# A change to a kernel

A Trainium2 kernel in Tile for eight cores. Each change is traced through the code before it is run; then its result is given, and at the end why.

## The inputs

From the reference program:

~~~python
kernel_name = 'mk_adaln_d1_jaxref_r4_297c4b'
~~~

The reference program's inputs, by name, type and shape, before any split over the cores:

~~~text
L0_attn_hidden_states: bfloat16 [2, 2048, 256]
L0_attn_ln_gamma: bfloat16 [256]
L0_attn_ln_beta: bfloat16 [256]
L0_attn_W_qkv: bfloat16 [768, 256]
L0_attn_b_qkv: bfloat16 [768]
L0_attn_W_out: bfloat16 [256, 256]
L0_attn_b_out: bfloat16 [256]
L0_ffn_gate_w: bfloat16 [8, 256]
L0_ffn_gate_b: bfloat16 [8]
L0_ffn_w1: bfloat16 [8, 256, 256]
L0_ffn_b1: bfloat16 [8, 256]
L0_ffn_w2: bfloat16 [8, 256, 256]
L0_ffn_b2: bfloat16 [8, 256]
L0_ffn_w3: bfloat16 [8, 256, 256]
L0_ffn_b3: bfloat16 [8, 256]
L0_c: bfloat16 [2, 256]
L0_wmod: bfloat16 [256, 1536]
~~~

## The kernel

This version passes the check below.

~~~python
import numpy as np
import concourse.bass as bass
import concourse.tile as tile
from concourse import mybir
from concourse.libnrt import (
    PhysicalAddress,
    get_dma_mask_from_physical,
    logical_to_physical_core_id,
)
from concourse.masks import make_identity
F32 = mybir.dt.float32
BF = mybir.dt.bfloat16
U32 = mybir.dt.uint32
ALU = mybir.AluOpType
ACTF = mybir.ActivationFunctionType
ET = mybir.EngineType
EPS = 1e-5
VW = 17
SLOT = 1024 + 4 * 16 * VW
BLOCKS = [(0, 0, 128), (1, 0, 128), (2, 0, 128), (3, 0, 64), (3, 64, 64)]
TORD = (0, 2, 1, 3)
RATE = 0.58
def input_shard_spec():
    return {
        "L0_attn_hidden_states": ("core_a", ("core_b", "hbm"), None),
        "L0_c": ("core_a", None),
    }
def _phys(arm, r):
    chip = arm.logical - arm.logical % 8
    return logical_to_physical_core_id(chip + r, arm.node_id_4, trn_type="TRN2")
def _engines(mask, n, taken=0):
    mine = [e for e in range(16) if (mask & ~taken) >> e & 1][:n]
    assert len(mine) == n
    return sum(1 << e for e in mine)
def kernel(tc, ins, outs):
    nc = tc.nc
    V, S, P, T = nc.vector, nc.scalar, nc.gpsimd, nc.tensor
    g = lambda n: ins["L0_" + n]
    x_d, c_d, wmod_d = g("attn_hidden_states"), g("c"), g("wmod")
    out_d = outs[0]
    nb = len(BLOCKS)
    with (
        tc.sbuf_pool(name="sb", bufs=1) as sb,
        tc.sbuf_pool(name="wk", bufs=2) as wk,
        tc.psum_pool(name="ps", bufs=1) as ps,
    ):
        rot = [6, 7]
        def bank(k, shape, dt=F32, name="bk"):
            return ps.tile(shape, dt, offset=2048 * k, name=name)
        def otile(shape, dt=F32):
            rot.append(rot.pop(0))
            return bank(rot[-1], shape, dt, "o")
        res = sb.tile([128, 4, 256], BF, name="res")
        gbuf = sb.tile([128, 4, 8, 256], BF, name="gbuf")
        rslow = sb.tile([128, 4, 256], BF, name="rslow")
        gslow = sb.tile([128, 4, 8, 256], BF, name="gslow")
        rall = sb.tile([128, 4, 17], F32, name="rall")
        flag = sb.tile([128, 2], BF, name="flag")
        gflag = sb.tile([128, 8, 2], BF, name="gflag")
        ok = sb.tile([1, 1], mybir.dt.int32, name="ok")
        cc = sb.tile([128, 2], BF, name="cc")
        nc.scalar.dma_start(out=cc[:], in_=c_d[0].rearrange("(c p) -> p c", p=128))
        xt = sb.tile([128, 4, 256], BF, name="xt")
        xv = x_d[0].rearrange("(t p) f -> p t f", p=128)
        nc.sync.dma_start(out=xt[:, 0:2], in_=xv[:, 0:2])
        wm = sb.tile([128, 2, 512], BF, name="wm")
        wm2 = sb.tile([128, 2, 1024], BF, name="wm2")
        wmv = wmod_d[:, :].rearrange("(c p) n -> p c n", p=128)
        nc.sync.dma_start(out=wm[:], in_=wmv[:, :, 0:512])
        nc.sync.dma_start(out=xt[:, 2:4], in_=xv[:, 2:4])
        wqkv = sb.tile([128, 6, 256], BF, name="wqkv")
        nc.sync.dma_start(out=wqkv[:], in_=g("attn_W_qkv")[:, :].rearrange("(n p) f -> p n f", p=128))
        pcol = sb.tile([128, 10], BF, name="pcol")
        nc.sync.dma_start(out=pcol[:, 0:2], in_=g("attn_ln_gamma")[:].rearrange("(c p) -> p c", p=128))
        nc.sync.dma_start(out=pcol[:, 2:4], in_=g("attn_ln_beta")[:].rearrange("(c p) -> p c", p=128))
        nc.sync.dma_start(out=pcol[:, 4:10], in_=g("attn_b_qkv")[:].rearrange("(c p) -> p c", p=128))
        tab = np.zeros((128, 14), np.float32)
        par = (np.arange(128) // 16) % 2
        tab[:, 0] = 0.25 * (par == 0)
        tab[:, 1] = 0.25 * (par == 1)
        tab[:, 2:10] = np.arange(8)
        for r in range(4):
            tab[32 * r : 32 * r + 32, 10 + r] = 1.0
        tab_d = nc.inline_tensor(tab)
        ct = sb.tile([128, 14], F32, name="ct")
        nc.sync.dma_start(ct[:], tab_d[:])
        nc.sync.dma_start(out=wm2[:], in_=wmv[:, :, 512:1536])
        wo = sb.tile([128, 2, 256], BF, name="wo")
        nc.sync.dma_start(out=wo[:], in_=g("attn_W_out")[:, :].rearrange("(n p) f -> p n f", p=128))
        rows = sb.tile([24, 256], BF, name="rows")
        nc.sync.dma_start(out=rows[0:8, :], in_=g("ffn_gate_w")[:, :])
        nc.sync.dma_start(out=rows[8:16, :], in_=g("ffn_b1")[:, :])
        nc.sync.dma_start(out=rows[16:24, :], in_=g("ffn_b2")[:, :])
        bo = sb.tile([128, 256], BF, name="bo")
        nc.sync.dma_start(out=bo[:], in_=g("attn_b_out")[:].partition_broadcast(128))
        gateb = sb.tile([128, 8], BF, name="gateb")
        nc.sync.dma_start(out=gateb[:], in_=g("ffn_gate_b")[:].partition_broadcast(128))
        brow = sb.tile([128, 2, 2, 128], BF, name="brow")
        nc.gpsimd.memset(brow[:], 0.0)
        for l, nm in enumerate(("ffn_b1", "ffn_b2")):
            for o in range(2):
                nc.sync.dma_start(out=brow[4 * o : 4 * o + 4, l],
                                  in_=g(nm)[:, o * 128 : o * 128 + 128].rearrange("(p j) f -> j p f", p=2))
        b3 = sb.tile([8, 256], BF, name="b3")
        nc.sync.dma_start(out=b3[:], in_=g("ffn_b3")[:, :])
        w1 = sb.tile([128, 8, 2, 256], BF, name="w1")
        w2 = sb.tile([128, 8, 2, 256], BF, name="w2")
        w3 = sb.tile([128, 8, 2, 256], BF, name="w3")
        order = tc.manual_schedule(engines={ET.PE, ET.Activation, ET.DVE, ET.Pool})
        order.__enter__()
        warm = sb.tile([128, 1], F32, name="warm")
        V.memset(warm[:], 0.0)
        S.activation(warm[:], warm[:], ACTF.Exp)
        negsel = sb.tile([128, 16], F32, name="negsel")
        nhalf = sb.tile([128, 4], F32, name="nhalf")
        V.memset(nhalf[:], -0.5)
        idb = sb.tile([128, 128], BF, name="idb")
        make_identity(nc, idb[:])
        kv0 = sb.tile([128, SLOT], BF, name="kv0")
        kvr = [sb.tile([128, SLOT], BF, name=f"kvr{d}") for d in range(3)]
        def vslot(t):
            return t[:, 1024:SLOT].rearrange("p (t h e) -> p t h e", t=4, h=16)
        P.memset(vslot(kv0)[:, :, :, 16:17], 1.0)
        idf = sb.tile([128, 128], F32, name="idf")
        make_identity(nc, idf[:])
        def rstd(dst, var, sl=slice(0, 128)):
            n = dst.shape[1]
            P.tensor_scalar(dst, var, EPS, None, op0=ALU.add)
            P.tensor_tensor(dst, dst, nhalf[sl, 0:n], op=ALU.pow)
        mv = sb.tile([128, 4, 2], F32, name="mv")
        rs = sb.tile([128, 4], F32, name="rs")
        def ln_stats(dst_mv, src):
            st = wk.tile([128, 6], F32, name="st", bufs=4)
            V.bn_stats(out=st[:], in_=src)
            V.bn_aggr(out=dst_mv, in_=st[:])
        for t in range(2):
            ln_stats(mv[:, t, :], xt[:, t, :])
        rstd(rs[:, 0:2], mv[:, 0:2, 1])
        nm1 = sb.tile([128, 1], F32, name="nm1")
        P.tensor_scalar(nm1[:], mv[:, 1, 0:1], rs[:, 1:2], -1.0, op0=ALU.mult, op1=ALU.mult)
        ex = sb.tile([128, 2], F32, name="ex")
        S.activation(ex[:], cc[:], ACTF.Exp, scale=-1.0)
        V.tensor_scalar(ex[:], ex[:], 1.0, None, op0=ALU.add)
        V.reciprocal(ex[:], ex[:])
        sbc = sb.tile([128, 2, 2, 128], BF, name="sbc")
        V.tensor_tensor(sbc[:, 0], ex[:].unsqueeze(2).to_broadcast([128, 2, 128]),
                        cc[:].unsqueeze(2).to_broadcast([128, 2, 128]), op=ALU.mult)
        shi = sbc[:, 0, :, 0]
        for t in range(2, 4):
            ln_stats(mv[:, t, :], xt[:, t, :])
        rstd(rs[:, 2:4], mv[:, 2:4, 1])
        colsa = sb.tile([128, 10], F32, name="colsa")
        V.tensor_copy(colsa[:], pcol[:])
        sa = sb.tile([128, 256], F32, name="sa")
        c1 = sb.tile([128, 256], F32, name="c1")
        pms = [bank(6, [128, 256], name="pm"), bank(7, [128, 256], name="pm")]
        for half in (1, 0):
            for k in range(2):
                T.matmul(pms[half][:], lhsT=sbc[:, 0, k, :], rhs=wm[:, k, half * 256 : half * 256 + 256], start=k == 0, stop=k == 1)
        n1 = sb.tile([128, 256], F32, name="n1")
        S.activation(n1[:], xt[:, 1, :], ACTF.Identity, bias=nm1[:], scale=rs[:, 1:2])
        V.tensor_scalar(c1[:], pms[1][:], 1.0, None, op0=ALU.add)
        S.copy(sa[:], pms[0][:])
        wT = sb.tile([128, 2, 768], BF, name="wT")
        wTr = sb.tile([128, 2, 512], BF, name="wTr")
        pw = [bank(c, [128, 768], BF, "pw") for c in range(2)]
        for c in range(2):
            for n in range(6):
                T.transpose(pw[c][:, n * 128 : n * 128 + 128], wqkv[:, n, c * 128 : c * 128 + 128], idb[:])
        for c in range(2):
            S.activation(wT[:, c, :], pw[c][:], ACTF.Copy, scale=colsa[:, c : c + 1])
        for c in range(2):
            S.copy(wTr[:, c, 0:256], pw[c][:, 0:256])
        h = sb.tile([128, 4, 256], F32, name="h")
        ys = sb.tile([128, 4, 256], BF, name="ys")
        xnT = sb.tile([128, 2, 4, 128], BF, name="xnT")
        qp = sb.tile([128, 2, 4, 2, 128], BF, name="qp")
        qz = [sb.tile([128, 4, 2, 2, 128], BF, name=f"qz{t}") for t in range(4)]
        bqc = sb.tile([128, 2], F32, name="bqc")
        mv2s, rs2s, nm2s = {}, {}, {}
        def stats(t):
            tmp = wk.tile([128, 256], F32, name="tmp")
            V.scalar_tensor_tensor(tmp[:], xt[:, t, :], mv[:, t, 0:1], c1[:], op0=ALU.subtract, op1=ALU.mult)
            V.scalar_tensor_tensor(h[:, t, :], tmp[:], rs[:, t : t + 1], sa[:], op0=ALU.mult, op1=ALU.add)
        def stats2(t):
            mv2s[t] = mv2 = wk.tile([128, 2], F32, name="mv2", bufs=4)
            rs2s[t] = rs2 = wk.tile([128, 1], F32, name="rs2", bufs=4)
            nm2s[t] = nm2 = wk.tile([128, 1], F32, name="nm2", bufs=4)
            ln_stats(mv2[:], h[:, t, :])
            V.tensor_scalar(rs2[:], mv2[:, 1:2], EPS, None, op0=ALU.add)
            P.tensor_tensor(rs2[:], rs2[:], nhalf[:, 0:1], op=ALU.pow)
            if t < 3:
                P.tensor_scalar(nm2[:], mv2[:, 0:1], rs2[:], -1.0, op0=ALU.mult, op1=ALU.mult)
        def norm2(t):
            if t < 3:
                S.activation(ys[:, t, :], h[:, t, :], ACTF.Identity, bias=nm2s[t][:], scale=rs2s[t][:])
            else:
                V.tensor_scalar(ys[:, t, :], h[:, t, :], mv2s[t][:, 0:1], rs2s[t][:], op0=ALU.subtract, op1=ALU.mult)
        turned = {}
        def turn(t):
            turned[t] = pt = bank(2 if t == 0 else 7, [128, 256], BF, "pt")
            for c in range(2):
                T.transpose(pt[:, c * 128 : c * 128 + 128], ys[:, t, c * 128 : c * 128 + 128], idb[:])
        def x_evac(t):
            V.tensor_copy(xnT[:, :, t, :], turned[t][:].rearrange("p (c q) -> p c q", c=2))
        def q_mm(t, pq):
            for n in range(2):
                for c in range(2):
                    T.matmul(pq[:, n * 128 : n * 128 + 128], lhsT=wT[:, c, n * 128 : n * 128 + 128],
                             rhs=xnT[:, c, t, :], start=c == 0, stop=c == 1)
        def q_evac(t, pq):
            for n in range(2):
                V.scalar_tensor_tensor(
                    qp[:, n, t], pq[:, n * 128 : n * 128 + 128].unsqueeze(1).to_broadcast([128, 2, 128]),
                    bqc[:, n : n + 1], ct[:, 0:2].unsqueeze(2).to_broadcast([128, 2, 128]),
                    op0=ALU.add, op1=ALU.mult)
        pkvs = {}
        def proj(t):
            if t == 0:
                pkvs["q"] = pq = bank(4, [128, 256], name="pq")
                q_mm(0, pq[:])
            if t == 0:
                pk, pv = bank(3, [128, 256], name="pk")[:], bank(5, [128, 256], name="pv")[:]
            else:
                pkv = bank((0, 5, 6, 6)[t], [128, 512], name="pkv")
                pk, pv = pkv[:, 0:256], pkv[:, 256:512]
            pkvs[t] = pk, pv
            for n in range(2):
                for c in range(2):
                    T.matmul(pk[:, n * 128 : n * 128 + 128], lhsT=wT[:, c, 256 + n * 128 : 384 + n * 128],
                             rhs=xnT[:, c, t, :], start=c == 0, stop=c == 1)
            for c in range(2):
                T.matmul(pv, lhsT=xnT[:, c, t, :], rhs=wT[:, c, 512:768], start=c == 0, stop=c == 1)
        def k_evac(t):
            (S.copy if t == 0 else V.tensor_copy)(kv0[:, 0:1024].rearrange("p (n q) -> p n q", n=2)[:, :, t * 128 : t * 128 + 128],
                          pkvs[t][0].rearrange("p (n q) -> p n q", n=2))
        def v_evac(t):
            (S.copy if t < 1 else V.tensor_copy)(
                vslot(kv0)[:, t, :, 0:16], pkvs[t][1].rearrange("p (h d) -> p h d", h=16))
        cctx = tc.collective(replica_groups=[list(range(8))], shared_outs=[k[:] for k in kvr] + [gbuf[:], gslow[:], gflag[:]], sems=5 + nb)
        cx = cctx.__enter__()
        def send():
            for arm in tc.SwitchCoreId([ET.Pool]):
                me = arm.logical % 8
                taken = 0
                for d in range(1, 4):
                    ph = _phys(arm, me ^ d)
                    m = _engines(get_dma_mask_from_physical(arm.pa.phys, ph), 5, taken)
                    taken |= m
                    pa = PhysicalAddress.from_phys(ph)
                    cx.remote_dma_fused([bass.RemoteDMATransfer(
                        dma_engine_mask=m, srcs=[kv0[:]],
                        dsts=[bass.Dst(kvr[d - 1][:], rid=pa.rid, pnc=pa.pnc, write_sem=cx.sems[d - 1].sem)])])
            for d in range(3):
                cx.wait_inc(cx.sems[d], 5, acquire=[kvr[d][:]])
        def slot(kt):
            return kv0[:] if kt < 4 else kvr[kt // 4 - 1][:]
        def kslot(n, kt):
            j = TORD[kt % 4]
            return slot(kt)[:, n * 512 + j * 128 : n * 512 + j * 128 + 128]
        cols = sb.tile([128, 2, 24], F32, name="cols")
        ga = sb.tile([128, 256], F32, name="ga")
        gb = sb.tile([128, 256], F32, name="gb")
        gbb = sb.tile([128, 256], BF, name="gbb")
        modc = sb.tile([128, 4], F32, name="modc")
        woT = sb.tile([128, 2, 256], BF, name="woT")
        boe = sb.tile([128, 256], F32, name="boe")
        base = sb.tile([128, 4, 256], F32, name="base")
        wtmp = sb.tile([128, 4, 2, 2, 32], BF, name="wtmp")
        ind = sb.tile([128, 8, 64], BF, name="ind")
        ones = sb.tile([128, 128], BF, name="ones")
        def setup():
            for w, nm in ((w1, "ffn_w1"), (w2, "ffn_w2"), (w3, "ffn_w3")):
                P.tensor_copy(w[0:1, 0, 0, 0:1], kvr[0][0:1, 0:1])
                nc.sync.dma_start(out=w[:], in_=g(nm)[:, :, :].rearrange("e (c p) o -> p e c o", p=128))
            sf = sb.tile([128, 2], F32, name="sf")
            V.tensor_tensor(sf[:], ex[:], cc[:], op=ALU.mult)
            V.tensor_tensor(sbc[:, 1], sf[:].unsqueeze(2).to_broadcast([128, 2, 128]), sbc[:, 0], op=ALU.subtract)
            for t in range(4):
                if t:
                    pq = otile([128, 256])
                    q_mm(t, pq[:])
                    q_evac(t, pq[:])
                    yield 0.8, -9
                for r in range(4):
                    V.tensor_scalar(qz[t][:, r], qp[:, :, t], ct[:, 10 + r : 11 + r], None, op0=ALU.mult)
                spread.add(t)
                yield 0.8, -9
            pm2 = otile([128, 2, 256])
            for i, off in enumerate((0, 768)):
                for k in range(4):
                    T.matmul(pm2[:, i], lhsT=sbc[:, k // 2, k % 2, :], rhs=wm2[:, k % 2, off : off + 256], start=k == 0, stop=k == 3)
            src = wk.tile([128, 2, 256], F32, name="gsrc", bufs=1)
            V.tensor_copy(src[:], pm2[:])
            sg = wk.tile([128, 2, 256], F32, name="sg", bufs=1)
            V.tensor_scalar(sg[:], src[:], 0.0, 2.0, op0=ALU.is_ge, op1=ALU.mult)
            V.tensor_scalar(sg[:], sg[:], -1.0, None, op0=ALU.add)
            V.scalar_tensor_tensor(src[:], src[:], -1.0, src[:], op0=ALU.mult, op1=ALU.max)
            for i, dst in enumerate((ga, gb)):
                V.scalar_tensor_tensor(dst[:], src[:, i], 0.25, sg[:, i], op0=ALU.max, op1=ALU.mult)
            yield 1.2, 0.3
            pv = otile([128, 2, 256], BF)
            for c in range(2):
                for n in range(2):
                    T.transpose(pv[:, c, n * 128 : n * 128 + 128], wqkv[:, 4 + n, c * 128 : c * 128 + 128], idb[:])
            V.tensor_copy(wTr[:, :, 256:512], pv[:])
            yield 1.2, 0.3
            woN = sb.tile([128, 2, 256], BF, name="woN")
            pw = otile([128, 2, 256], BF)
            for c in range(2):
                for n in range(2):
                    T.transpose(pw[:, c, n * 128 : n * 128 + 128], wo[:, n, c * 128 : c * 128 + 128], idb[:])
            V.tensor_copy(woN[:], pw[:])
            for i in range(4):
                V.tensor_copy(wtmp[:, i], wo[:, i % 2, :].rearrange("o (t r e) -> o r t e", t=2, r=4)[:, 2 * (i // 2) : 2 * (i // 2) + 2])
            yield 1.2, 0.3
            pbv = otile([128, 2])
            for n in range(2):
                for c in range(2):
                    T.matmul(pbv[:, n : n + 1], lhsT=wTr[:, c, 256 + n * 128 : 384 + n * 128], rhs=pcol[:, 2 + c : 3 + c],
                             start=c == 0, stop=c == 1)
            bvc = sb.tile([128, 2], F32, name="bvc")
            V.tensor_tensor(bvc[:], pbv[:], colsa[:, 8:10], op=ALU.add)
            bvb = sb.tile([128, 2, 128], BF, name="bvb")
            V.tensor_copy(bvb[:], bvc[:].unsqueeze(2).to_broadcast([128, 2, 128]))
            yield 0.6, -9
            pb = otile([128, 256])
            for c in range(2):
                T.matmul(pb[:], lhsT=bvb[:, c, :], rhs=woN[:, c, :], start=c == 0, stop=c == 1)
            V.tensor_tensor(boe[:], pb[:], bo[:], op=ALU.add)
            for t in range(4):
                P.tensor_tensor(base[:, t, :], h[:, t, :], boe[:], op=ALU.add)
                P.tensor_tensor(base[:, t, :], base[:, t, :], ga[:], op=ALU.mult)
                P.tensor_tensor(base[:, t, :], base[:, t, :], xt[:, t, :], op=ALU.add)
            yield 0.6, -9
            pw = otile([128, 2, 256], BF)
            for c in range(2):
                for n in range(2):
                    T.transpose(pw[:, c, n * 128 : n * 128 + 128], wtmp[:, 2 * c + n].rearrange("p a b c -> p (a b c)"), idb[:])
            V.tensor_tensor(woT[:], pw[:], ga[:].unsqueeze(1).to_broadcast([128, 2, 256]), op=ALU.mult)
            yield 0.6, -9
            pt = otile([128, 2, 24], BF)
            for c in range(2):
                T.transpose(pt[:, c, :], rows[:, c * 128 : c * 128 + 128], idb[0:24, 0:24])
            V.tensor_copy(cols[:], pt[:])
            yield 0.6, -9
            pc = otile([128, 4])
            for j in range(4):
                off = 256 + 128 * j
                for k in range(2):
                    T.matmul(pc[:, j : j + 1], lhsT=wm2[:, k, off : off + 128], rhs=shi[:, k : k + 1], start=k == 0, stop=k == 1)
            V.tensor_copy(modc[:, 0:2], pc[:, 0:2])
            V.tensor_scalar(modc[:, 2:4], pc[:, 2:4], 1.0, None, op0=ALU.add)
            V.tensor_copy(gbb[:], gb[:])
            V.tensor_copy(ind[:], idb[:, 0:8].unsqueeze(2).to_broadcast([128, 8, 64]))
            V.memset(ones[:], 1.0)
            V.tensor_tensor(b3[:], b3[:], gbb[0:8], op=ALU.mult)
            yield 0.6, -9
            for e in range(8):
                V.tensor_tensor(w3[:, e], w3[:, e], gbb[:].unsqueeze(1).to_broadcast([128, 2, 256]), op=ALU.mult)
                yield 0.6, -9
        sent = []
        def flush_out(b):
            blk, p0, nq = BLOCKS[b]
            od = out_d[:, :, :].rearrange("a (r b p) f -> b p (a r) f", r=4, p=128)
            nc.sync.dma_start(out=od[blk][p0 : p0 + nq], in_=gbuf[p0 : p0 + nq, blk])
        tail = []
        def finish(b):
            if slow:
                return
            blk, p0, nq = BLOCKS[b]
            sl = slice(p0, p0 + nq)
            sent.append(cx.remote_dma_broadcast_einops(
                gbuf[sl, blk], res[sl, blk, :], remote_sem=cx.sems[3 + b], repeat="R p f -> S p R f"))
            if b:
                flush_out(b - 1)
            cx.wait_inc(cx.sems[3 + b], sent[b], acquire=[gbuf[sl, blk]])
        slow = []
        def guard():
            cl = wk.tile([128, 68], F32, name="cl", bufs=1)
            flat = rall[:].rearrange("p a b -> p (a b)")
            c2 = wk.tile([128, 68], F32, name="c2", bufs=1)
            P.tensor_scalar(cl[:], flat, 1e-33, None, op0=ALU.is_ge)
            P.tensor_scalar(c2[:], flat, 1e30, None, op0=ALU.is_le)
            P.tensor_tensor(c2[:], cl[:], c2[:], op=ALU.mult)
            return c2
        def guard2(c2):
            V.tensor_reduce(flag[:, 0:1], c2[:], axis=mybir.AxisListType.X, op=ALU.min)
            P.tensor_copy(flag[:, 1:2], flag[:, 0:1])
            fsent = cx.remote_dma_broadcast_einops(
                gflag[:], flag[:], remote_sem=cx.sems[3 + nb], repeat="R p f -> S p R f")
            cx.wait_inc(cx.sems[3 + nb], fsent, acquire=[gflag[:]])
        def verdict():
            pf = otile([1, 16])
            T.matmul(pf[:], lhsT=ones[:, 0:1], rhs=gflag[:].rearrange("p a b -> p (a b)"), start=True, stop=True)
            okf = wk.tile([1, 1], F32, name="okf", bufs=1)
            V.tensor_reduce(okf[:], pf[:], axis=mybir.AxisListType.X, op=ALU.min)
            V.tensor_scalar(ok[:], okf[:], 127.5, None, op0=ALU.is_ge)
        def redo():
            slow.append(True)
            V.tensor_scalar(negsel[:], idb[:, 0:16], -1.0, None, op0=ALU.mult)
            V.tensor_tensor(negsel[:], negsel[:], idb[:, 16:32], op=ALU.subtract)
            nonlocal ctx
            for b, (t, p0, nq) in enumerate(BLOCKS):
                ctx = bank(5, [128, 512], name="ctx")
                V.memset(ctx[:], 0.0)
                sl = slice(p0, p0 + nq)
                m = wk.tile([128, 16], F32, name="rowmax")
                part = wk.tile([128, 4], F32, name="part")
                for hd in range(16):
                    n, r, par_ = hd // 8, hd % 8 // 2, hd % 2
                    for s in range(4):
                        sp = bank(s, [128, 512], name="smax")
                        T.matmul(sp[sl], lhsT=qz[t][:, r, n, par_, sl], rhs=slot(4 * s)[:, n * 512 : n * 512 + 512],
                                 start=True, stop=True)
                        V.tensor_reduce(part[sl, s : s + 1], sp[sl], axis=mybir.AxisListType.X, op=ALU.max)
                    V.tensor_reduce(m[sl, hd : hd + 1], part[sl], axis=mybir.AxisListType.X, op=ALU.max)
                mp = wk.tile([128, 128], BF, name="mparts")
                V.memset(mp[:], 0.0)
                V.tensor_copy(mp[sl, 0:16], m[sl])
                V.tensor_tensor(m[sl], m[sl], mp[sl, 0:16], op=ALU.subtract)
                V.tensor_copy(mp[sl, 16:32], m[sl])
                mt = otile([128, 128], BF)
                T.transpose(mt[:], mp[:], idb[:])
                mz = wm2[:].rearrange("p a (b c) -> p (a b) c", c=128)
                for hd in range(16):
                    V.tensor_scalar(mz[:, hd, 0:nq], mt[:, sl], negsel[:, hd : hd + 1], None, op0=ALU.mult)
                for kt in range(16):
                    pts = []
                    for r in range(4):
                        sp = bank(r, [128, 4 * nq], name="sslow")
                        for n in range(2):
                            T.matmul(sp[:, n * 2 * nq : (n + 1) * 2 * nq].rearrange("p (a q) -> p a q", a=2),
                                     lhsT=kslot(n, kt), rhs=qz[t][:, r, n, :, sl], start=True, stop=False)
                            T.matmul(sp[:, n * 2 * nq : (n + 1) * 2 * nq].rearrange("p (a q) -> p a q", a=2),
                                     lhsT=ones[:], rhs=mz[:, 8 * n + 2 * r : 8 * n + 2 * r + 2, 0:nq], start=False, stop=True)
                        pt = wk.tile([128, 1536], BF, name="pt", bufs=6)
                        S.activation(pt[:, 0 : 4 * nq], sp[:], ACTF.Exp)
                        pts.append(pt)
                    for r in range(4):
                        for ii in range(4):
                            hd = 8 * (ii // 2) + 2 * r + ii % 2
                            T.matmul(ctx[32 * ii : 32 * ii + VW, r * nq : r * nq + nq],
                                     lhsT=vslot(slot(kt))[:, TORD[kt % 4], hd, :], rhs=pts[r][:, ii * nq : ii * nq + nq],
                                     start=kt == 0 and r == 0, stop=kt == 15, skip_group_check=True)
                for _ in post(b):
                    pass
                for _ in side.pop():
                    pass
            inc = 0
            for blk in range(4):
                inc += cx.remote_dma_broadcast_einops(
                    gslow[:, blk], rslow[:, blk, :], remote_sem=cx.sems[4 + nb], repeat="R p f -> S p R f")
            cx.wait_inc(cx.sems[4 + nb], inc, acquire=[gslow[:]])
            od = out_d[:, :, :].rearrange("a (r b p) f -> b p (a r) f", r=4, p=128)
            for blk in range(4):
                nc.sync.dma_start(out=od[blk], in_=gslow[:, blk])
        def post(b):
            blk, p0, nq = BLOCKS[b]
            sl = slice(p0, p0 + nq)
            cT = wk.tile([128, 4, 128], BF, name="cT")
            src = ctx[:, 0 : 4 * nq].rearrange("p (r q) -> p r q", r=4)
            V.tensor_copy(cT[:, :, 0:nq], src)
            yield 0.7, 0.3
            tp = otile([128, 16, 32], BF)
            for r in range(4):
                T.transpose(tp[sl, 4 * r : 4 * r + 4, :].rearrange("p a b -> p (a b)"), cT[:, r, 0:nq], idb[:])
            rden = rall[:, blk, 0:16]
            V.reciprocal(rden[sl], tp[sl, :, 16])
            cn = wk.tile([128, 16, 16], BF, name="cn")
            V.tensor_tensor(cn[sl], tp[sl, :, 0:16], rden[sl].unsqueeze(2).to_broadcast([nq, 16, 16]), op=ALU.mult)
            yield 0.6, 0.5
            tp2 = otile([128, 2, 128], BF)
            cnf = cn[sl].rearrange("p a b -> p (a b)")
            for c in range(2):
                T.transpose(tp2[:, c, 0:nq], cnf[:, c * 128 : c * 128 + 128], idb[sl, sl])
            cnT = wk.tile([128, 2, 128], BF, name="cnT")
            V.tensor_copy(cnT[:, :, 0:nq], tp2[:, :, 0:nq])
            yield 0.2, 0.5
            ao = otile([128, 256])
            for c in range(2):
                T.matmul(ao[sl], lhsT=cnT[:, c, 0:nq], rhs=woT[:, c, :], start=c == 0, stop=c == 1)
            x1 = wk.tile([128, 256], F32, name="x1", bufs=4)
            V.tensor_tensor(x1[sl], ao[sl], base[sl, blk, :], op=ALU.add)
            mv = wk.tile([128, 2], F32, name="mvp")
            st = wk.tile([128, 6], F32, name="stp")
            V.bn_stats(out=st[sl], in_=x1[sl])
            V.bn_aggr(out=mv[sl], in_=st[sl])
            rs = rall[:, blk, 16:17]
            V.tensor_scalar(rs[sl], mv[sl, 1:2], EPS, None, op0=ALU.add)
            P.tensor_tensor(rs[sl], rs[sl], nhalf[sl, 0:1], op=ALU.pow)
            yield 1.2, 1.4
            if b == nb - 1 and not slow:
                c2 = guard()
            z = wk.tile([128, 256], F32, name="z")
            V.tensor_scalar(z[sl], x1[sl], mv[sl, 0:1], rs[sl], op0=ALU.subtract, op1=ALU.mult)
            h2f = wk.tile([128, 2, 128], F32, name="h2f")
            h2 = wk.tile([128, 2, 128], BF, name="h2", bufs=4)
            for c in range(2):
                zt = otile([128, 128])
                T.transpose(zt[:, 0:nq], z[sl, c * 128 : c * 128 + 128], idf[sl, sl])
                V.tensor_scalar(h2f[:, c, 0:nq], zt[:, 0:nq], modc[:, 2 + c : 3 + c], modc[:, c : c + 1],
                                op0=ALU.mult, op1=ALU.add)
            V.tensor_copy(h2[:, :, 0:nq], h2f[:, :, 0:nq])
            yield 1.2, 0.9
            cw = wk.tile([128, 8], F32, name="cw", bufs=4)
            cwT = wk.tile([8, 128], BF, name="cwT", bufs=4)
            cwd = wk.tile([128, 8, 64], BF, name="cwd", bufs=2) if nq == 64 else None
            side.append(ffn(b, h2, x1, cw, cwT, cwd))
            yield 0, 0
            def gate():
                lgp = otile([128, 8])
                for c in range(2):
                    T.matmul(lgp[sl], lhsT=h2f[:, c, 0:nq], rhs=cols[:, c, 0:8], start=c == 0, stop=c == 1)
                lg = wk.tile([128, 8], F32, name="lg")
                V.tensor_tensor(lg[sl], lgp[sl], gateb[sl], op=ALU.add)
                mx = wk.tile([128, 8], F32, name="mx")
                V.max(out=mx[sl], in_=lg[sl])
                ix = wk.tile([128, 8], U32, name="ix")
                V.max_index(out=ix[sl], in_max=mx[sl], in_values=lg[sl])
                ixf = wk.tile([128, 2], F32, name="ixf")
                V.tensor_copy(ixf[sl], ix[sl, 0:2])
                nm = wk.tile([128, 1], F32, name="nm")
                V.tensor_scalar(nm[sl], mx[sl, 0:1], -1.0, None, op0=ALU.mult)
                pe = wk.tile([128, 8], F32, name="pe")
                den = wk.tile([128, 1], F32, name="den")
                S.activation(pe[sl], lg[sl], ACTF.Exp, bias=nm[sl], accum_out=den[sl])
                return pe, den, ixf
            def gate2(pe, den, ixf):
                V.reciprocal(den[sl], den[sl])
                m2 = wk.tile([128, 8], F32, name="m2")
                P.tensor_scalar(cw[sl], ct[sl, 2:10], ixf[sl, 0:1], pe[sl, 0:1], op0=ALU.is_equal, op1=ALU.mult)
                P.tensor_scalar(m2[sl], ct[sl, 2:10], ixf[sl, 1:2], pe[sl, 1:2], op0=ALU.is_equal, op1=ALU.mult)
                cwb = wk.tile([128, 8], BF, name="cwb")
                P.tensor_tensor(cw[sl], cw[sl], m2[sl], op=ALU.add)
                P.tensor_scalar(cw[sl], cw[sl], den[sl], None, op0=ALU.mult)
                P.tensor_copy(cwb[sl], cw[sl])
                return cwb
            def bias3(cwb):
                cwp = otile([8, 128], BF)
                T.transpose(cwp[:, 0:nq], cwb[sl], idb[sl, sl])
                V.tensor_copy(cwT[:, 0:nq], cwp[:, 0:nq])
            if b == nb - 1 and not slow:
                guard2(c2)
            gt = gate()
            yield 0.9, 1.5
            cwb = gate2(*gt)
            if nq == 64:
                V.tensor_tensor(cwd[sl], cw[sl].unsqueeze(2).to_broadcast([64, 8, 64]),
                                idb[sl, sl].unsqueeze(1).to_broadcast([64, 8, 64]), op=ALU.mult)
            yield 0.1, 1.0
            bias3(cwb)
            yield 0.2, 0
        def ffn(b, h2, x1, cw, cwT, cwd):
            blk, p0, nq = BLOCKS[b]
            sl = slice(p0, p0 + nq)
            acc = wk.tile([128, 256], F32, name="acc", bufs=2)
            ep = 256 // nq
            count = [0]
            def layer(p, w, src, bcol):
                po = otile([128, ep, 2, nq])
                for j in range(ep):
                    for o in range(2):
                        for c in range(2):
                            T.matmul(po[:, j, o, :], lhsT=w[:, p * ep + j, c, o * 128 : o * 128 + 128],
                                     rhs=src(j)[:, c, 0:nq], start=c == 0, stop=c == 1)
                dst = wk.tile([128, ep, 2, nq], BF, name="hid", bufs=6)
                count[0] += 1
                for j in range(ep):
                    for o in range(2):
                        bias = cols[:, o, bcol + p * ep + j : bcol + p * ep + j + 1]
                        if tail and count[0] % 2:
                            S.activation(dst[:, j, o, :], po[:, j, o, :], ACTF.Relu, bias=bias)
                        else:
                            V.tensor_scalar(dst[:, j, o, :], po[:, j, o, :], bias, 0.0, op0=ALU.add, op1=ALU.max)
                return dst
            def layer3(e, srcs):
                po = otile([128, 2, 256])
                for j in range(2):
                    for c in range(2):
                        T.matmul(po[sl, j], lhsT=srcs[j][:, c, :], rhs=w3[:, e + j, c, :], start=c == 0, stop=c == 1)
                for j in range(2):
                    dst = (rslow if slow else res)[sl, blk, :] if e + j == 7 else acc[sl]
                    V.scalar_tensor_tensor(dst, po[sl, j], cw[sl, e + j : e + j + 1], acc[sl], op0=ALU.mult, op1=ALU.add)
            def layer_m(p, w, l, src):
                po = otile([128, 2, 4, 64])
                flat = po[:].rearrange("p a b c -> p (a b c)")
                T.matmul(flat, lhsT=brow[:, l, p, :], rhs=ind[:].rearrange("p a b -> p (a b)"), start=True, stop=False)
                for j in range(4):
                    for o in range(2):
                        for c in range(2):
                            T.matmul(po[:, o, j, :], lhsT=w[:, p * 4 + j, c, o * 128 : o * 128 + 128],
                                     rhs=src(j)[:, c, 0:64], start=False, stop=(j, o, c) == (3, 1, 1))
                return po, wk.tile([128, 2, 4, 64], BF, name="hidm", bufs=6)
            h1, hh2 = {}, {}
            if nq == 64:
                assert tail
                for p in range(2):
                    po, h1[p] = layer_m(p, w1, 0, lambda j: h2[:])
                    S.activation(h1[p][:], po[:], ACTF.Relu)
                    yield 0, 0
                pcw = bank(4 if p0 else 3, [128, 8, 64], name="pcw")
                T.matmul(pcw[:].rearrange("p a b -> p (a b)"), lhsT=ones[sl, :], rhs=cwd[sl].rearrange("p a b -> p (a b)"),
                         start=True, stop=True)
                cwbc = wk.tile([128, 8, 64], BF, name="cwbc")
                S.copy(cwbc[:], pcw[:])
                yield 0, 0
                pz = bank(5 if p0 else 2, [128, 256], name="pz")
                for p in range(2):
                    po, hh2[p] = layer_m(p, w2, 1, lambda j: h1[p][:, :, j])
                    V.scalar_tensor_tensor(
                        hh2[p][:].rearrange("p o j t -> p o (j t)"), po[:].rearrange("p o j t -> p o (j t)"), 0.0,
                        cwbc[:, 4 * p : 4 * p + 4].rearrange("p j t -> p (j t)").unsqueeze(1).to_broadcast([128, 2, 256]),
                        op0=ALU.max, op1=ALU.mult)
                    yield 0, 0
                T.matmul(pz[sl], lhsT=cwT[:, 0:nq], rhs=b3[:], start=True, stop=False)
                for p in range(2):
                    for j in range(4):
                        for c in range(2):
                            T.matmul(pz[sl], lhsT=hh2[p][:, c, j, :], rhs=w3[:, 4 * p + j, c, :],
                                     start=False, stop=(p, j, c) == (1, 3, 1))
                    yield 0, 0
                V.tensor_tensor((rslow if slow else res)[sl, blk, :], pz[sl], x1[sl], op=ALU.add)
                finish(b)
                return
            np_ = 8 // ep
            for p in range(np_ + 2):
                if p < np_:
                    h1[p] = layer(p, w1, lambda j: h2[:], 8)
                    yield 1.04, -9
                if 1 <= p < np_ + 1:
                    hh2[p - 1] = layer(p - 1, w2, lambda j: h1[p - 1][:, j], 16)
                    yield 1.04, -9
                if p == 2:
                    pz = otile([128, 256])
                    T.matmul(pz[sl], lhsT=cwT[:, 0:nq], rhs=b3[:], start=True, stop=True)
                    V.tensor_tensor(acc[sl], pz[sl], x1[sl], op=ALU.add)
                if 2 <= p:
                    for k in range(0, ep, 2):
                        layer3((p - 2) * ep + k, [hh2[p - 2][:, k], hh2[p - 2][:, k + 1]])
                        yield 0.9, -9
            finish(b)
        jobs = []
        for b, (t, p0, nq) in enumerate(BLOCKS):
            w = 128 // nq
            jobs += [(b, tuple(range(kt, kt + w)), r) for kt in range(0, 16, w) for r in range(4)]
        units = []
        for b in range(nb):
            mine = [j for j in jobs if j[0] == b]
            while mine:
                n = 2 if len(units) % 2 or len(mine) in (2, 4) else 3
                units.append(mine[:n])
                mine = mine[n:]
        spread = set()
        side, chain = [setup()], []
        def qk(u, js, dense):
            sp = bank(3 * (u % 2), [128, 1024 if u % 2 else 1536], name="sp")
            cur = [[] for _ in js]
            for jj, (b, kts, r) in enumerate(js):
                t, p0, nq = BLOCKS[b]
                for k, kt in enumerate(kts):
                    for n in range(2):
                        o = jj * 512 + k * 4 * nq + n * 2 * nq
                        dst = sp[:, o : o + 2 * nq].rearrange("p (a q) -> p a q", a=2)
                        if dense and t in spread:
                            cur[jj].append((dst, kslot(n, kt), qz[t][:, r, n, :, p0 : p0 + nq]))
                        else:
                            cur[jj].append((dst, kslot(n, kt)[32 * r : 32 * r + 32, :],
                                            qp[32 * r : 32 * r + 32, n, t, :, p0 : p0 + nq]))
            for m in range(max(len(c) for c in cur)):
                for c in cur:
                    if m < len(c):
                        T.matmul(c[m][0], lhsT=c[m][1], rhs=c[m][2], start=True, stop=True)
            return sp
        def pvm(js, pt):
            for jj, (b, kts, r) in enumerate(js):
                t, p0, nq = BLOCKS[b]
                for k, kt in enumerate(kts):
                    for ii in range(4):
                        hd = 8 * (ii // 2) + 2 * r + ii % 2
                        o = jj * 512 + k * 4 * nq + ii * nq
                        T.matmul(ctx[32 * ii : 32 * ii + VW, r * nq : r * nq + nq],
                                 lhsT=vslot(slot(kt))[:, TORD[kt % 4], hd, :], rhs=pt[:, o : o + nq],
                                 start=kt == 0 and r == 0, stop=kt == 15, skip_group_check=True)
                if kts[-1] == 15 and r == 3:
                    gen = post(b)
                    chain.append(gen)
                    advance(gen, chain)
                    return True
        ready, clock = {}, {"t": 0.0, "dve": 0.0}
        def advance(gen, queue):
            w = next(gen, None)
            if w is None:
                queue.remove(gen)
                return False
            cost, lat = w
            clock["dve"] = max(clock["dve"], clock["t"] + 0.3) + cost
            ready[gen] = clock["dve"] + lat
            return True
        clock["c"] = 0.0
        def step():
            if chain and ready.get(chain[0], 0) <= clock["t"]:
                advance(chain[0], chain)
            setting = side and side[0].__name__ == "setup"
            clock["c"] = min(clock["c"] + (1.0 if setting else RATE), 2.0)
            if side and ready.get(side[0], 0) <= clock["t"] and clock["c"] >= 1.0:
                clock["c"] -= 1.0
                if not advance(side[0], side) and side:
                    advance(side[0], side)
        pend = []
        def unit(u):
            js = units[u]
            dense = u % 2 == 1 or not side or side[0].__name__ == "setup"
            sp = qk(u, js, dense)
            pt = wk.tile([128, 1536], BF, name="pt", bufs=6)
            n = 512 * len(js)
            S.activation(pt[:, 0:n], sp[:, 0:n], ACTF.Exp)
            if u % 2 == 0 and u > 4:
                while len(pend) > 1:
                    if pvm(*pend.pop(0)):
                        break
                clock["t"] += 0.6
            if u > 3:
                step()
            clock["t"] += 0.44 * n / 512 + 0.05 - (0.6 if u % 2 == 0 and u > 4 else 0)
            pend.append((js, pt))
        pb0 = bank(7, [128, 2], name="pb0")
        stats(0)
        P.tensor_tensor(n1[:], n1[:], c1[:], op=ALU.mult)
        stats2(0)
        P.tensor_tensor(h[:, 1, :], n1[:], sa[:], op=ALU.add)
        stats(2)
        stats2(2)
        stats(3)
        norm2(0)
        turn(0)
        for n in range(2):
            for c in range(2):
                T.matmul(pb0[:, n : n + 1], lhsT=wTr[:, c, n * 128 : n * 128 + 128], rhs=pcol[:, 2 + c : 3 + c],
                         start=c == 0, stop=c == 1)
        x_evac(0)
        stats2(1)
        V.tensor_tensor(bqc[:], pb0[:], colsa[:, 4:6], op=ALU.add)
        proj(0)
        norm2(2)
        turn(2)
        q_evac(0, pkvs["q"][:])
        x_evac(2)
        k_evac(0)
        norm2(1)
        v_evac(0)
        stats2(3)
        proj(2)
        unit(0)
        turn(1)
        x_evac(1)
        k_evac(2)
        v_evac(2)
        proj(1)
        norm2(3)
        unit(1)
        k_evac(1)
        v_evac(1)
        turn(3)
        x_evac(3)
        proj(3)
        k_evac(3)
        v_evac(3)
        send()
        ctx = bank(5, [128, 512], name="ctx")
        V.memset(ctx[:], 0.0)
        for u in range(2, len(units)):
            unit(u)
        for p in pend:
            pvm(*p)
        rot[:] = [6, 7, 0, 1]
        tail.append(True)
        while chain or side:
            for queue in (chain, side):
                for gen in queue[:2] if queue is chain else queue[:1]:
                    advance(gen, queue)
        verdict()
        order.__exit__(None, None, None)
        okv = nc.values_load(ok[0:1, 0:1], min_val=0, max_val=1)
        with tc.If(okv == 0) as cmp:
            redo()
        with cmp.Else():
            flush_out(nb - 1)
        cctx.__exit__(None, None, None)
~~~

## The check

Each version is built for the chip and then run in the instruction-level simulator with its race detector on. The run must end, and the outputs must be finite and agree with the reference within bounds. A version can fail by a data race, a semaphore race, a deadlock, NaN or inf, wrong values, a read of memory that it has not written, or a refusal by the build. The simulator fills memory that was never written with NaN and refuses most reads of bytes that still belong to an earlier tile. Tile gives a tile its slot at its first write; tiles of one tag take their slots in the order in which the code first writes them, while other ready work may be reordered; a deadlock over slots is found when the kernel is built.

## Change 1, to the kernel above

~~~diff
--- before.py
+++ after.py
@@ -19,7 +19,7 @@
 SLOT = 1024 + 4 * 16 * VW
 BLOCKS = [(0, 0, 128), (1, 0, 128), (2, 0, 128), (3, 0, 64), (3, 64, 64)]
 TORD = (0, 2, 1, 3)
-RATE = 0.58
+RATE = 0.75
 def input_shard_spec():
     return {
         "L0_attn_hidden_states": ("core_a", ("core_b", "hbm"), None),
@@ -507,6 +507,7 @@
             cwT = wk.tile([8, 128], BF, name="cwT", bufs=4)
             cwd = wk.tile([128, 8, 64], BF, name="cwd", bufs=2) if nq == 64 else None
             side.append(ffn(b, h2, x1, cw, cwT, cwd))
+            ready[side[-1]] = clock["dve"] + 0.8
             yield 0, 0
             def gate():
                 lgp = otile([128, 8])
@@ -635,6 +636,7 @@
                     pz = otile([128, 256])
                     T.matmul(pz[sl], lhsT=cwT[:, 0:nq], rhs=b3[:], start=True, stop=True)
                     V.tensor_tensor(acc[sl], pz[sl], x1[sl], op=ALU.add)
+                    yield 0.5, -9
                 if 2 <= p:
                     for k in range(0, ep, 2):
                         layer3((p - 2) * ep + k, [hh2[p - 2][:, k], hh2[p - 2][:, k + 1]])
@@ -689,6 +691,7 @@
                     return True
         ready, clock = {}, {"t": 0.0, "dve": 0.0}
         def advance(gen, queue):
+            print("STEP", round(clock["t"],2), round(clock["dve"],2), gen.__name__, clock.get("n"))
             w = next(gen, None)
             if w is None:
                 queue.remove(gen)
@@ -698,11 +701,15 @@
             ready[gen] = clock["dve"] + lat
             return True
         clock["c"] = 0.0
-        def step():
+        def chain_step():
             if chain and ready.get(chain[0], 0) <= clock["t"]:
                 advance(chain[0], chain)
+        def ffn_active():
+            return side and side[0].__name__ == "ffn" and ready.get(side[0], 0) <= clock["t"]
+        def step(u):
+            chain_step()
             setting = side and side[0].__name__ == "setup"
-            clock["c"] = min(clock["c"] + (1.0 if setting else RATE), 2.0)
+            clock["c"] = min(clock["c"] + (1.0 if setting or u >= 84 else RATE), 2.0)
             if side and ready.get(side[0], 0) <= clock["t"] and clock["c"] >= 1.0:
                 clock["c"] -= 1.0
                 if not advance(side[0], side) and side:
@@ -710,18 +717,20 @@
         pend = []
         def unit(u):
             js = units[u]
-            dense = u % 2 == 1 or not side or side[0].__name__ == "setup"
+            dense = not ffn_active() and u % 4 != 2
             sp = qk(u, js, dense)
             pt = wk.tile([128, 1536], BF, name="pt", bufs=6)
             n = 512 * len(js)
             S.activation(pt[:, 0:n], sp[:, 0:n], ACTF.Exp)
+            if u > 3:
+                chain_step()
             if u % 2 == 0 and u > 4:
                 while len(pend) > 1:
                     if pvm(*pend.pop(0)):
                         break
                 clock["t"] += 0.6
             if u > 3:
-                step()
+                step(u)
             clock["t"] += 0.44 * n / 512 + 0.05 - (0.6 if u % 2 == 0 and u > 4 else 0)
             pend.append((js, pt))
         pb0 = bank(7, [128, 2], name="pb0")
@@ -774,6 +783,7 @@
         for p in pend:
             pvm(*p)
         rot[:] = [6, 7, 0, 1]
+        print("TAILSIDE", len(chain), len(side), clock)
         tail.append(True)
         while chain or side:
             for queue in (chain, side):
~~~

### Trace

1. Hunks in order.
- `RATE` goes from 0.58 to 0.75: the share of `step` calls that advance `side[0]` rises.
- In `post`, `ready[side[-1]] = clock["dve"] + 0.8` gives a new `ffn` a start time. It touches no memory.
- In `ffn`, a new `yield 0.5, -9` after `acc` is formed from `pz`. The 128-row `ffn` now has 13 yields.
- `print` in `advance`, and later "TAILSIDE": no instructions.
- `chain_step` is split out, `ffn_active` is new, and `step(u)` adds a full token per call for `u >= 84`.
- In `unit`, `dense = not ffn_active() and u % 4 != 2`, and a second `chain_step` runs before the `pvm` pops. These change the choice of `qz` or `qp` operands and the order of `post`, `ffn` and `pvm` code.

2. Names. `ready` and `clock` are bound after `post` is defined but before any `post` runs, so the closure resolves, in `redo` too. `clock.get("n")` prints None. `ffn_active` may return `[]`, which `not` accepts.

3. Could the new `dense` rule put two row tiles into one PSUM bank? A job has a single `r`, and its destination starts at `o = jj * 512`, which is one bank per job. An odd unit that is no longer dense therefore writes banks 3 and 4 with one row group each. The Trainium skill's PSUM page names different row tiles in one bank as the hazard; within one unit `jj * 512` keeps them apart. A dense even unit reads `qz[t]` only when `t in spread`, which is set after its writes.

4. Does the added yield strand a tile? `pz` is fully read by the `V.tensor_tensor(acc[sl], ...)` before the yield, and `acc` is touched only by this `ffn`. Nothing is lost there.

5. Unit counts. Blocks 0 to 2 have 64 jobs each, grouped 3, 2, 3, 2 with a last pair 2, 2: 26 units each. Block 2 is units 52 to 77, block 3 is 78 to 90, block 4 is 91 to 103. A three-job unit adds 1.37 to `clock["t"]`, a two-job unit 0.93. At u=78 the pops leave unit 77 pending; u=80 pops it and starts `post(2)`.

6. The order that matters is between two generators. `post(b)` appends `ffn` on its 6th advance, then runs `gate` (7th), `gate2` (8th) and `bias3` (9th). `bias3` is the only writer of `cwT`. `ffn` reads `cwT` in `lhsT=cwT[:, 0:nq], rhs=b3[:]` at p == 2. Its advances are l1; l1; l2; l1; l2; then the 6th traces the `pz` matmul. Nothing in `ffn` checks that `bias3` has run. The only guards are token pace and the new `ready` line, which covers the first advance alone; later `ready` values subtract 9. Under manual scheduling the traced order is the order of the PE. Is the 6th advance still behind `bias3`?

7. Block 1 first, with t=0 at the start of u=54. `post(1)` advances at 0, 1.37, 2.90, 4.60, then `ready` is 7.50 and t reaches 7.50 in u=60: a floating tie.
If the tie passes, `ffn(1)` is appended and first advanced in u=63 (10.57). `gate` falls in u=64, `gate2` in u=66 (14.40 against 14.31), `bias3` in u=68 (16.10 against 15.99). Tokens start at 2 and lose 0.25 net each, so five advances run in u=63 to 67, u=68 is skipped, and the 6th is in u=69. That is behind `bias3`.
If the tie fails, `bias3` lands at the start of u=70 and the 6th advance later in u=70. It holds, narrowly.

8. Block 2, with t=0 at u=80. By then `ffn(1)` has finished or has only its end left, so `clock["dve"]` adds no delay. The times repeat up to u=89 (t=10.57), but every step from u=84 adds 1.0, so no step is skipped.
Tie passed:
- u=89: append, dve 10.87; ffn advance 1, dve 11.91.
- u=90, t=11.50: `gate`, dve 12.81, ready 14.31; ffn 2, dve 13.85.
- u=91, t=12.43: ffn 3, dve 14.89.
- u=92, t=13.36: `pvm` ends block 3 and starts `post(3)`, dve 15.59; at 13.96 `post(2)` is still short of 14.31; ffn 4, dve 16.63.
- u=93, t=14.73: `gate2`, dve 16.73, ready 17.73; ffn 5, dve 17.77.
- u=94, t=15.66 then 16.26: both below 17.73, so no `bias3`; ffn 6 traces the `pz` matmul.
- u=96, t=17.96: `bias3` at last writes `cwT`.

9. The other side of the tie. The append comes at the start of u=90; `gate` follows at 12.10 with ready 14.80; ffn 1 runs in u=90, ffn 2 in 91, ffn 3 in 92, ffn 4 in 93 (14.73 is still below 14.80). `gate2` is in u=94 with dve 18.26 and ready 19.26. ffn 5 is in u=94 and ffn 6 in u=95 at t=17.03. `bias3` needs 19.26, hence u=97. The read comes first on this branch as well.

10. What does that read find? `cwT` is a fresh tile of tag `cwT` (`bufs=4`); block 2 is its third user, so no earlier tile's bytes lie in that slot. Tile gives a slot at the first write, and the first write is traced two units later. No dependency can reach forward to it, so the matmul names bytes nobody has written. `cw` is written by `gate2` before the first `layer3`, so only `cwT` is at fault.

11. Could `assert tail` fire earlier in the trace? In the first branch `ffn(2)` ends on its 14th advance in u=102. `post(3)` cannot move until `post(2)` leaves the chain in u=98; it then runs its 2nd advance at 20.86, 3rd at 22.56 and 4th at 24.86, so `ffn(3)` is not yet appended by u=103. The second branch runs later still. The assertion stays quiet.

12. Weighing. The PSUM banks, the dense operands and the extra yield hold up. The higher pace from u=84 lets `ffn(2)` reach its `cwT` matmul before `post(2)` traces `bias3`, on both outcomes of the rounding tie. The forecast is a read of a tile that has not been written, found at the build or as unwritten bytes in the simulator.

Verdict before the run: it reads memory that it has not written, or goes out of bounds (chance of passing: 6 in 100).

### Result

The version read memory that it had not written, or went out of bounds.

~~~text
concourse.bass_interp.WorkerFailure: Worker process crashed during simulation: 1 (exit code 1), 2 (exit code 1), 3 (exit code 1), 4 (exit code 1), 5 (exit code 1), 6 (exit code 1), 7 (exit code 1), 8 (exit code 1)
Worker 1 raised RuntimeError: Attempt to read data for sbuf tensor cwT_4292 (id: 257) accessed memory that's uninitialized
(The other workers' errors are in this exception's `raised`, and on stderr.)
~~~

## Trying a fix

Steps 6, 8 and 9 found this fault. The message's `cwT_4292`, an uninitialized sbuf tensor, fits the `lhsT=cwT[:, 0:nq]` read traced before `bias3`. `u >= 84` supplies the excess pace. A repair must make the order explicit inside `ffn`, because pace constants only move it.

~~~diff
--- before.py
+++ after.py
@@ -552,4 +552,5 @@
             yield 0.1, 1.0
             bias3(cwb)
+            biased.add(b)
             yield 0.2, 0
         def ffn(b, h2, x1, cw, cwT, cwd):
@@ -601,4 +602,6 @@
                     S.activation(h1[p][:], po[:], ACTF.Relu)
                     yield 0, 0
+                while b not in biased:
+                    yield 0, -9
                 pcw = bank(4 if p0 else 3, [128, 8, 64], name="pcw")
                 T.matmul(pcw[:].rearrange("p a b -> p (a b)"), lhsT=ones[sl, :], rhs=cwd[sl].rearrange("p a b -> p (a b)"),
@@ -634,4 +637,6 @@
                     yield 1.04, -9
                 if p == 2:
+                    while b not in biased:
+                        yield 0, -9
                     pz = otile([128, 256])
                     T.matmul(pz[sl], lhsT=cwT[:, 0:nq], rhs=b3[:], start=True, stop=True)
@@ -655,4 +660,5 @@
                 mine = mine[n:]
         spread = set()
+        biased = set()
         side, chain = [setup()], []
         def qk(u, js, dense):
~~~

Both forms of `ffn` now pause until `post` of the same block has traced `bias3`, which also follows `gate2`, so `cwT`, `cw` and `cwd` are written first. `post` never waits for `ffn`, and `redo` exhausts `post` first, so the pauses end. The new risk is that `ffn(2)` spills into the tail and changes bank rotation or slot order; tracing stays in dependency order and `assert tail` only gets safer. A hidden fault elsewhere in the new pacing remains possible. Chance of passing: 86 in 100.

The patched version passed the check.

The run confirms that the build and the simulator accept the gated order; nothing was run on a chip. The patch cures the fault and keeps the change's pacing. While a pause lasts, the side queue traces nothing and its steps spend tokens; the gate before `pcw` waits for `bias3`, though `cwd` needs only `gate2`. No run tested that hunk alone. "`u >= 84` supplies the excess pace" is false: by recount `RATE = 0.75` alone suffices. "Inside `ffn`" is too strict: appending the `ffn` to `side` only after `bias3` would also force the order (not run).

## Why change 1 failed

The deciding rule, from the code and the simulator's message: a tile must be written earlier in traced order than a matmul reads it. Before the change no line of the main loop forced this between `post` and `ffn`; there only the slower pace kept the write first.

A chip would be harmed (not run): the PE would multiply leftover SBUF bytes into `acc`.

The trace in hindsight. The verdict before the run was right. Steps 6, 8 and 9 decided it: advance order in both generators, then block 2's units. The simulator's message settles step 12's "at the build or as unwritten bytes": the build went through.

Step 7, "lose 0.25 net each": the cap at 2.0 makes the first advance cost a full 1.0, and only the later ones 0.25; its u=63 to 67 is still right.

Step 8, "adds no delay": if block 1's tie fails, `ffn(1)`'s 13th advance in u=79 leaves `clock["dve"]` at 0.40, so `post(2)` is ready at 1.40, past 1.37. The read then falls in u=95, still ahead of `bias3`.

Block 0 was not traced. If its own tie fails, `ffn(0)` delays `post(1)` in the same way, a case that step 7 leaves out: `bias3` is then traced in u=70 at 19.00, just ahead of the 6th advance in the same `step`, so block 1 still holds.

Step 12 credits "the higher pace from u=84". By recount, not run, `RATE = 0.75` without it puts block 2's read in u=95 and `bias3` in u=96, or in u=96 and u=97 on the other side of the tie.

To carry over. When a change alters the pace of interleaved generators under a manual schedule, list every tile one writes and another reads, and find a line that forces the write to be traced first; pacing constants force nothing.
